# A change to a kernel

A Trainium2 kernel in raw Bass. Each change is traced through the code before it is run; then its result is given, and at the end why.

## The kernel

This version passes the check below. Lines that stand in the diff are not repeated here, as marked.

~~~python
from contextlib import ExitStack
import concourse.bass as bass
from concourse import mybir
F32 = mybir.dt.float32
F32R = mybir.dt.float32r
I32 = mybir.dt.int32
ALU = mybir.AluOpType
ACT = mybir.ActivationFunctionType
AX = mybir.AxisListType
ENG = mybir.EngineType
def cond_resid_kernel(nc, x, idx, w0, Wg, Wu, Wd, A_in, B_all, A_down, out):
    S, C, D = x.shape
    N, R2, BW = B_all.shape
    R = R2 // 2
    I = Wg.shape[1]
    P = 128
    SG = P // C
    G = S // SG
    K = D // P
    CH = 512
    NC = I // CH
    T = CH // P
    KK = NC * T
# ... lines 24 to 29 stand in the diff
            return ctx.enter_context(nc.sbuf_tensor(name, shape, dt))
        def sem(name):
            return ctx.enter_context(nc.semaphore(name))
        def bank(name):
            return ctx.enter_context(nc.psum_tensor(name, [P, 512], F32))
        idx_i = sb("idx_i", [P, S], I32)
        idx_f = sb("idx_f", [P, G, SG])
        own = sb("own", [P, 2 * SG])
        idx_own = sb("idx_own", [P, G])
        n_row = sb("n_row", [P, N])
        act_warm = sb("act_warm", [P, 1])
        onehot = sb("onehot", [P, G, N])
        idx_sel = sb("idx_sel", [P, G, SG])
        ident = sb("ident", [P, P])
# ... lines 44 to 49 stand in the diff
        xT = sb("xT", [P, G, 4, P])
        xs_hi = sb("xs_hi", [P, 2, 4, P], F32R)
        xs_lo = sb("xs_lo", [P, 2, 4, P], F32R)
        a_raw = sb("a_raw", [P, 2, N, K, R])
        a_grp = sb("a_grp", [P, 2, K, 2, SG, R])
        xa = sb("xa", [P, 2, 2, SG, 2, R])
        w_raw = sb("w_raw", [P, NC, 2, K, CH])
        w_hi = sb("w_hi", [P, 2, K, I], F32R)
        w_lo = sb("w_lo", [P, 2, K, I], F32R)
        row = sb("row", [P, 1], I32)
        row_bit = sb("row_bit", [P, 1], I32)
        is_lo = sb("is_lo", [P, 1])
        sign_lo = sb("sign_lo", [P, 1])
        b_raw = sb("b_raw", [P, 2, 2 * I])
        bd_raw = sb("bd_raw", [P, 2, D])
# ... lines 65 to 71 stand in the diff
        h = sb("h", [P, 2, T, P])
        hT_hi = sb("hT_hi", [P, 2, T, P], F32R)
        hT_lo = sb("hT_lo", [P, 2, T, P], F32R)
        xd = sb("xd", [P, SG, 2, R])
        xd_hi = sb("xd_hi", [P, P], F32R)
        xd_lo = sb("xd_lo", [P, P], F32R)
        out_sb = sb("out_sb", [P, 2, D])
        gate_ps = [bank(f"gate_ps{i}") for i in range(2)]
        up_ps = [bank(f"up_ps{i}") for i in range(2)]
        y_ps = [bank(f"y_ps{i}") for i in range(2)]
        hT_ps = bank("hT_ps")
        side_ps = bank("side_ps")
        def l0_at(g):
            return (gate_ps[g] if g < 2 else side_ps)[:, 0:D]
        def x1T_at(g):
            return (up_ps[g] if g < 2 else side_ps)[:, D:D + K * P]
        def a_at(g):
            return (y_ps[g] if g < 2 else side_ps)[:, 0:2 * LR]
        def xaT_at(g):
            return (hT_ps, side_ps)[min(g, 1)][:, D:D + 2 * P]
        idx_in = sem("idx_in")
        w0_in = sem("w0_in")
        x_in = [sem(f"x_in{i}") for i in range(G // 2)]
        a_in = sem("a_in")
        wg_in = [sem(f"wg_in{c}") for c in range(NC)]
        wu_in = [sem(f"wu_in{c}") for c in range(NC)]
        ad_in = sem("ad_in")
# ... lines 99 to 108 stand in the diff
        consts_ready = sem("consts_ready")
        out_sent = [sem(f"out_sent{i}") for i in range(2)]
        dve_step = sem("dve_step")
# ... lines 112 to 118 stand in the diff
        x1_ready = sem("x1_ready")
        x1T_done = sem("x1T_done")
        x1T_ready = sem("x1T_ready")
        a_grp_ready = sem("a_grp_ready")
        a_done = sem("a_done")
        xa_ready = sem("xa_ready")
        xaT_done = sem("xaT_done")
        xaT_ready = sem("xaT_ready")
        split_hi = sem("split_hi")
# ... lines 128 to 134 stand in the diff
        h_ready = sem("h_ready")
        hT_done = sem("hT_done")
        hT_hi_ready = sem("hT_hi_ready")
        hT_lo_ready = sem("hT_lo_ready")
        down_done = sem("down_done")
        xd_ready = sem("xd_ready")
        xdT_done = sem("xdT_done")
        xd_hi_ready = sem("xd_hi_ready")
        xd_lo_ready = sem("xd_lo_ready")
        y_done = sem("y_done")
        out_ready = sem("out_ready")
# ... lines 146 to 164 stand in the diff
            return slice(LR, LR + D) if g % 2 == 0 else slice(0, D)
        tok = x.rearrange("(g s) c d -> (s c) g d", g=G)
        out_tok = out.rearrange("(g s) c d -> g (s c) d", g=G)
        block = ctx.enter_context(nc.Block())
        def load_x(eng, i):
            eng.dma_start(x_sb[:, 2 * i:2 * i + 2], tok[:, 2 * i:2 * i + 2]).then_inc(x_in[i], 16)
        def load_w(eng, c):
            for m, (W, arrived) in enumerate(((Wg, wg_in), (Wu, wu_in))):
                eng.dma_start(w_raw[:, c, m], W.rearrange("(p k) i -> p k i", k=K)[:, :, c * CH:(c + 1) * CH]
                              ).then_inc(arrived[c], 16)
# ... lines 175 to 181 stand in the diff
                _, ns = nc.values_load_multi_w_load_instructions(
# ... lines 183 to 199 stand in the diff
                    rows = B_all[bass.ds(ns[s], 1), :, 2 * I:BW].rearrange("a r i -> (a r) i")
                    sp.dma_start(bd_raw[s * C:(s + 1) * C, g % 2], rows).then_inc(bd_raw_in[g % 2], 16)
            def store(g):
                sp.wait_ge(out_ready, g + 1)
                sp.dma_start(out_tok[g], out_sb[:, g % 2]).then_inc(out_sent[g % 2], 16)
            gather_b(0)
            gather_b(1)
            for i in range(2, G // 2):
                load_x(sp, i)
            for g in range(G):
                if g + 2 < G:
                    gather_b(g + 2)
                if g >= 2:
                    store(g - 2)
            store(G - 2)
            store(G - 1)
            for b in range(2):
                sp.wait_ge(out_sent[b], 16 * (G // 2))
        @block.gpsimd
        def _(pool):
            pool.memset(ident[:], 0.0).then_inc(ident_step, 1)
# ... lines 221 to 227 stand in the diff
            def adapters(g):
                _, ns = nc.values_load_multi_w_load_instructions(
                    idx_i[0:1, SG * g:SG * (g + 1)], engines=[ENG.Pool], min_val=0, max_val=N - 1,
                    skip_runtime_bounds_check_because="adapter indices are 0..N-1")
                return ns
            def gather_a(g):
                ns = adapters(g)
                if g >= 2:
                    pool.wait_ge(a_done, g - 1)
                for s in range(SG):
                    last = pool.tensor_copy(
                        a_grp[:, g % 2, :, :, s, :],
                        a_raw[:, :, bass.ds(ns[s], 1), :, :].rearrange("p m a k r -> p k (m a) r"))
# ... lines 241 to 256 stand in the diff
            gather_a(2)
            for g in range(G):
                gather_ad(g)
                if g + 3 < G:
# ... lines 261 to 279 stand in the diff
                               ACT.Copy).then_inc(x1T_ready, 1)
            def xaT_out(g):
                act.wait_ge(xaT_done, g + 1)
                act.activation(xT[:, g, K:K + 2], xaT_at(g).rearrange("p (m t) -> p m t", m=2),
                               ACT.Copy).then_inc(xaT_ready, 1)
            def weight_hi(i):
# ... lines 286 to 324 stand in the diff
                    act.wait_ge(h_ready, q - 1)
                act.activation(sg[:, q % 2], gate_ps[q % 2][:], ACT.Silu).then_inc(silu_ready, 1)
            def hidden_hi(q):
                act.wait_ge(hT_done, q + 1)
                if q >= 2:
                    act.wait_ge(down_done, q - 1)
                act.activation(hT_hi[:, q % 2], hT_ps[:].rearrange("p (t n) -> p t n", t=T),
                               ACT.Copy).then_inc(hT_hi_ready, 1)
            def rank_hi(g):
                act.wait_ge(xdT_done, g + 1)
                if g + 3 < G:
                    act.wait_ge(xaT_done, g + 4)
                if g >= 1:
                    act.wait_ge(y_done, g)
                act.activation(xd_hi[:], side_ps[:, 0:P], ACT.Copy).then_inc(xd_hi_ready, 1)
            for q in range(Q + 1):
                g, c = q // NC, q % NC
                if q < Q:
                    silu(q)
                if q >= 1:
                    hidden_hi(q - 1)
                if c == 0 and g + 1 < G:
                    group_hi(g + 1)
                if c == 1 and g >= 1:
# ... lines 349 to 372 stand in the diff
                if g >= 4:
                    pe.wait_ge(xd_lo_ready, g - 3)
                pe.matmul(l0_at(g), w0_diag[:, g].rearrange("p s c -> p (s c)"), x_sb[:, g],
                          start=True, stop=True).then_inc(l0_done, 1)
            def x1_turn(g):
                if g == 0:
                    pe.wait_ge(ident_ready, 1)
                pe.wait_ge(x1_ready, g + 1)
                for k in range(K):
                    mm = pe.transpose(x1T_at(g)[:, k * P:(k + 1) * P], x1[:, g, k], ident[:])
                mm.then_inc(x1T_done, 1)
            def rank_in(g):
                pe.wait_ge(x1T_ready, g + 1)
                pe.wait_ge(a_grp_ready, g + 1)
                for k in range(K):
                    mm = pe.matmul(a_at(g), xT[:, g, k],
                                   a_grp[:, g % 2, k].rearrange("p m s r -> p (m s r)"),
                                   start=(k == 0), stop=(k == K - 1))
                mm.then_inc(a_done, 1)
            def xa_turn(g):
                pe.wait_ge(xa_ready, g + 1)
                for m in range(2):
# ... lines 395 to 419 stand in the diff
                g, c = q // NC, q % NC
                if c == 0:
                    pe.wait_ge(xs_hi_ready, g + 1)
# ... lines 423 to 433 stand in the diff
                    pe.wait_ge(xaT_ready, 1)
                else:
                    pe.wait_ge(hT_hi_ready, q)
                    pe.wait_ge(hT_lo_ready, q)
                for t in range(T):
                    mm = pe.transpose(hT_ps[:, t * P:(t + 1) * P], h[:, q % 2, t], ident[:])
                mm.then_inc(hT_done, 1)
# ... lines 441 to 447 stand in the diff
                    pe.wait_ge(split_hi, WD_SPLIT[c])
                    pe.wait_ge(split_lo, WD_SPLIT[c])
                pe.wait_ge(hT_hi_ready, q + 1)
                pe.wait_ge(hT_lo_ready, q + 1)
                at = 0 if g % 2 == 0 else LR
                ps = y_ps[g % 2][:, 0:LR + D]
                for t in range(T):
                    kk = c * T + t
                    hi, lo = (wdx[:, l, kk, at:at + LR + D] for l in range(2))
                    pe.matmul(ps, hT_hi[:, q % 2, t], hi, start=(kk == 0), stop=False)
                    pe.matmul(ps, hT_hi[:, q % 2, t], lo, start=False, stop=False)
                    mm = pe.matmul(ps, hT_lo[:, q % 2, t], hi, start=False, stop=(kk == KK - 1))
                mm.then_inc(down_done, 1)
            def rank_turn(g):
                pe.wait_ge(xd_ready, g + 1)
                if g >= 1:
                    pe.wait_ge(xd_lo_ready, g)
                if g + 3 < G:
                    pe.wait_ge(xa_ready, g + 4)
                pe.transpose(side_ps[:, 0:P], xd[:].rearrange("p s l r -> p (s l r)"), ident[:]).then_inc(xdT_done, 1)
            def rank_out(g):
                pe.wait_ge(bd_grp_ready, g + 1)
                pe.wait_ge(xd_hi_ready, g + 1)
                pe.wait_ge(xd_lo_ready, g + 1)
                ps = y_ps[g % 2][:, out_cols(g)]
# ... lines 473 to 479 stand in the diff
                    gate(q)
                if q >= 1:
                    hidden_turn(q - 1)
                if c == 0 and n < G:
                    l0(n)
                if c == 1 and g >= 1:
                    rank_turn(g - 1)
                if c == 1 and n < G:
                    xa_turn(n)
                if q < Q:
                    up(q)
                if c == 0 and n < G:
                    x1_turn(n)
                if c == 1 and g >= 1:
                    rank_out(g - 1)
                if q >= 1:
                    down(q - 1)
                if c == 0 and n < G:
                    rank_in(n)
            rank_turn(G - 1)
            rank_out(G - 1)
        @block.vector
        def _(dve):
            steps = 0
            def chain(ins):
                nonlocal steps
# ... lines 506 to 511 stand in the diff
            chain(dve.memset(own[:], 0.0))
# ... lines 513 to 518 stand in the diff
            chain(dve.tensor_tensor(idx_sel[:], idx_f[:], own_g, ALU.mult))
# ... lines 520 to 539 stand in the diff
                                  ALU.add).then_inc(x1_ready, 1)
            def xa_place(g):
                dve.wait_ge(a_done, g + 1)
                if g >= 2:
                    dve.wait_ge(xaT_done, g - 1)
                dve.tensor_tensor(
                    xa[:, g % 2].rearrange("p m s l r -> p (m s) l r"),
                    a_at(g).rearrange("p (j r) -> p j r", r=R).unsqueeze(2)
                    .to_broadcast([P, 2 * SG, 2, R]),
                    own[:].unsqueeze(2).unsqueeze(3).to_broadcast([P, 2 * SG, 2, R]), ALU.mult).then_inc(xa_ready, 1)
            def weight_lo(i):
# ... lines 551 to 584 stand in the diff
                                  hT_hi[:, q % 2].bitcast(F32), ALU.subtract).then_inc(hT_lo_ready, 1)
            def hidden(q):
                dve.wait_ge(silu_ready, q + 1)
                dve.wait_ge(up_done, q + 1)
                if q >= 2:
                    dve.wait_ge(hT_done, q - 1)
                dve.tensor_tensor(h[:, q % 2], up_ps[q % 2][:].rearrange("n (p t) -> n t p", t=T),
                                  sg[:, q % 2].rearrange("n (p t) -> n t p", t=T), ALU.mult).then_inc(h_ready, 1)
            def rank_place(g):
                dve.wait_ge(down_done, NC * (g + 1))
                if g >= 1:
                    dve.wait_ge(xdT_done, g)
                dve.tensor_tensor(
                    xd[:], y_ps[g % 2][:, rank_cols(g)].rearrange("p (s r) -> p s r", s=SG).unsqueeze(2)
                    .to_broadcast([P, SG, 2, R]),
                    own[:, 0:SG].unsqueeze(2).unsqueeze(3).to_broadcast([P, SG, 2, R]), ALU.mult).then_inc(xd_ready, 1)
            def rank_lo(g):
                dve.wait_ge(xd_hi_ready, g + 1)
                if g + 3 < G:
                    dve.wait_ge(xaT_ready, g + 4)
                dve.tensor_tensor(xd_lo[:], side_ps[:, 0:P], xd_hi[:].bitcast(F32), ALU.subtract).then_inc(xd_lo_ready, 1)
            def final(g):
                dve.wait_ge(y_done, g + 1)
                if g >= 2:
                    dve.wait_ge(out_sent[g % 2], 16 * (g // 2))
                dve.tensor_tensor(by_tile(out_sb[:, g % 2]), by_tile(y_ps[g % 2][:, out_cols(g)]), x1[:, g],
                                  ALU.add).then_inc(out_ready, 1)
            for q in range(Q + 1):
                g, c = q // NC, q % NC
                n = g + 2
                if c == 1 and g >= 1:
                    rank_place(g - 1)
                if c == 0 and n < G:
                    x1_add(n)
                if q >= 1:
                    hidden_lo(q - 1)
                if c == 1 and g >= 1:
# ... lines 622 to 640 stand in the diff
            rank_place(G - 1)
            rank_lo(G - 1)
            final(G - 1)
def kernel(x, itok_B_0_7, L0_cond_weights, L1_cond_Wg, L1_cond_Wu, L1_cond_Wd, L1_cond_Ag, L1_cond_Bg,
           L1_cond_Au, L1_cond_Bu, L1_cond_Ad, L1_cond_Bd):
    import numpy as _np
    import concourse.bacc as _bacc
    from concourse import mybir as _mybir
    from concourse.bass_utils import run_bass_kernel_spmd as _run
    P, T = 128, 4
    N, D, R = L1_cond_Ag.shape
    I = L1_cond_Ad.shape[1]
    a_in = _np.stack([L1_cond_Ag, L1_cond_Au]).reshape(2, N, P, D // P, R).transpose(2, 0, 1, 3, 4)
    a_down = _np.reshape(L1_cond_Ad, (N, I // (P * T), P, T, R)).transpose(2, 0, 1, 3, 4).reshape(P, N, I // P, R)
    w0 = _np.transpose(L0_cond_weights, (1, 2, 0))
    C = w0.shape[0]
    b_all = _np.concatenate([L1_cond_Bg, L1_cond_Bu, L1_cond_Bd], axis=2)
    data = {
        "x": x, "idx": itok_B_0_7, "w0": _np.concatenate([w0] * (P // C)),
        "Wg": L1_cond_Wg, "Wu": L1_cond_Wu, "Wd": L1_cond_Wd, "A_in": a_in,
        "B_all": _np.concatenate([b_all, b_all], axis=1), "A_down": a_down,
    }
    nc = _bacc.Bacc("TRN2", target_bir_lowering=False, num_devices=1)
    arrays, args = {}, []
    for name, a in data.items():
        a = _np.ascontiguousarray(a)
        arrays[f"in_{name}"] = a
        args.append(nc.dram_tensor(f"in_{name}", a.shape, _mybir.dt.from_np(a.dtype), kind="ExternalInput").ap())
    args.append(nc.dram_tensor("out_dram", x.shape, _mybir.dt.float32, kind="ExternalOutput").ap())
    cond_resid_kernel(nc, *args)
    r = _run(nc, [arrays], core_ids=[0])
    return r.results[0]["out_dram"]
~~~

## The check

Each version is built for the chip and then run in the instruction-level simulator with its race detector on. The run must end, and the outputs must be finite and agree with the reference within bounds. A version can fail by a data race, a semaphore race, a deadlock, NaN or inf, wrong values, a read of memory that it has not written, or a refusal by the build. The simulator fills memory that was never written with NaN and refuses most reads of bytes that still belong to an earlier tile.

## Change 1, to the kernel above

~~~diff
--- before.py
+++ after.py
@@ -24,6 +24,7 @@
     Q = G * NC
     LR = SG * R
     WX = 2 * LR + D
+    WARM = 14
     assert 2 * LR == P and SG * C == P and 2 * R == C and BW == 2 * I + D
     with ExitStack() as ctx:
         def sb(name, shape, dt=F32):
@@ -44,6 +45,7 @@
         w0_rep = sb("w0_rep", [P, C, N])
         w0_prod = sb("w0_prod", [P, 2, C, N])
         w0_own = sb("w0_own", [P, G, C])
+        pe_warm = sb("pe_warm", [P, P])
         w0_diag = sb("w0_diag", [P, G, SG, C])
         x_sb = sb("x_sb", [P, G, D])
         x1 = sb("x1", [P, G, K, P])
@@ -65,7 +67,7 @@
         b_grp = sb("b_grp", [P, 2, 2 * I], F32R)
         bd_grp = sb("bd_grp", [P, 2, D], F32R)
         ad_raw = sb("ad_raw", [P, N, KK, R])
-        ad_hl = sb("ad_hl", [P, N, 2, KK, R], F32R)
+        ad_grp = sb("ad_grp", [P, 2, KK, SG, R])
         wd_raw = sb("wd_raw", [P, NC, T, D])
         wdx = sb("wdx", [P, 2, KK, WX], F32R)
         sg = sb("sg", [P, 2, CH])
@@ -99,10 +101,8 @@
         wd_in = [sem(f"wd_in{c}") for c in range(NC)]
         b_raw_in = [sem(f"b_raw_in{i}") for i in range(2)]
         bd_raw_in = [sem(f"bd_raw_in{i}") for i in range(2)]
-        b_gate_hi_ready = sem("b_gate_hi_ready")
-        b_gate_ready = sem("b_gate_ready")
-        b_up_hi_ready = sem("b_up_hi_ready")
-        b_up_ready = sem("b_up_ready")
+        b_hi_ready = sem("b_hi_ready")
+        b_ready = sem("b_ready")
         bd_hi_ready = sem("bd_hi_ready")
         bd_grp_ready = sem("bd_grp_ready")
         row_ready = sem("row_ready")
@@ -112,7 +112,7 @@
         ident_step = sem("ident_step")
         ident_ready = sem("ident_ready")
         n_row_ready = sem("n_row_ready")
-        diag_zeroed = sem("diag_zeroed")
+        warm_ready = sem("warm_ready")
         w0_own_ready = sem("w0_own_ready")
         diag_ready = sem("diag_ready")
         l0_done = sem("l0_done")
@@ -128,7 +128,11 @@
         split_lo = sem("split_lo")
         xs_hi_ready = sem("xs_hi_ready")
         xs_lo_ready = sem("xs_lo_ready")
+        x1_hi_ready = sem("x1_hi_ready")
+        x1_lo_ready = sem("x1_lo_ready")
         ad_grp_ready = sem("ad_grp_ready")
+        ad_hi_ready = sem("ad_hi_ready")
+        ad_lo_ready = sem("ad_lo_ready")
         gate_done = sem("gate_done")
         up_done = sem("up_done")
         silu_ready = sem("silu_ready")
@@ -146,19 +150,23 @@
         def w_chunk(mat, c, arrived):
             cols = slice(c * CH, (c + 1) * CH)
             return (w_raw[:, c, mat], w_hi[:, mat, :, cols], w_lo[:, mat, :, cols], (arrived, 16))
+        def b_part(tile, c):
+            return tile.rearrange("p (m i) -> p m i", m=2)[:, :, c * CH:(c + 1) * CH]
         WD = slice(LR, LR + D)
+        OWN = [(0, 1), (1, 2), (2, 4), (4, 6), (6, 8)]
         splits = [
             w_chunk(0, 0, wg_in[0]),
             w_chunk(1, 0, wu_in[0]),
-            (ad_raw[:], ad_hl[:, :, 0], ad_hl[:, :, 1], (ad_in, 16)),
             w_chunk(0, 1, wg_in[1]),
             w_chunk(1, 1, wu_in[1]),
             (wd_raw[:, 0], wdx[:, 0, 0:T, WD], wdx[:, 1, 0:T, WD], (wd_in[0], 16)),
             (wd_raw[:, 1], wdx[:, 0, T:KK, WD], wdx[:, 1, T:KK, WD], (wd_in[1], 16)),
         ]
-        W_SPLIT, AD_SPLIT, WD_SPLIT = {(0, 0): 1, (1, 0): 2, (0, 1): 4, (1, 1): 5}, 3, (6, 7)
+        W_SPLIT, WD_SPLIT = {(0, 0): 1, (1, 0): 2, (0, 1): 3, (1, 1): 4}, (5, 6)
         def by_tile(ap):
             return ap.rearrange("q (p k) -> q k p", k=K)
+        def ad_cols(g):
+            return slice(0, LR) if g % 2 == 0 else slice(LR + D, WX)
         def rank_cols(g):
             return slice(0, LR) if g % 2 == 0 else slice(D, D + LR)
         def out_cols(g):
@@ -175,7 +183,7 @@
         @block.sync
         def _(sp):
             sp.dma_start(idx_i[:], idx.partition_broadcast(P)).then_inc(idx_in, 16)
-            sp.dma_start(w0_rep[:], w0).then_inc(w0_in, 16)
+            load_x(sp, 0)
             load_w(sp, 0)
             sp.wait_ge(idx_in, 16)
             def gather_b(g):
@@ -183,17 +191,17 @@
                     idx_i[0:1, SG * g:SG * (g + 1)], engines=[ENG.SP], min_val=0, max_val=N - 1,
                     skip_runtime_bounds_check_because="adapter indices are 0..N-1")
                 if g >= 2:
-                    sp.wait_ge(b_up_ready, g - 1)
+                    sp.wait_ge(b_ready, NC * (g - 1))
                 for s in range(SG):
                     rows = B_all[bass.ds(ns[s], 1), :, 0:2 * I].rearrange("a r i -> (a r) i")
                     sp.dma_start(b_raw[s * C:(s + 1) * C, g % 2], rows).then_inc(b_raw_in[g % 2], 16)
                 if g == 0:
-                    sp.dma_start(ad_raw[:], A_down).then_inc(ad_in, 16)
                     load_x(sp, 1)
                     load_w(sp, 1)
-                    for c in range(NC):
-                        sp.dma_start(wd_raw[:, c].rearrange("p t d -> p (t d)"),
-                                     Wd.rearrange("(c p t) d -> c p (t d)", c=NC, t=T)[c]).then_inc(wd_in[c], 16)
+                    sp.dma_start(ad_raw[:], A_down).then_inc(ad_in, 16)
+                if g < NC:
+                    sp.dma_start(wd_raw[:, g].rearrange("p t d -> p (t d)"),
+                                 Wd.rearrange("(c p t) d -> c p (t d)", c=NC, t=T)[g]).then_inc(wd_in[g], 16)
                 if g >= 2:
                     sp.wait_ge(bd_grp_ready, g - 1)
                 for s in range(SG):
@@ -221,7 +229,6 @@
             pool.wait_ge(ident_step, 1)
             pool.affine_select(out=ident[:], in_=ident[:], compare_op=ALU.not_equal, fill=1.0, base=0,
                                pattern=[[-1, P]], channel_multiplier=1).then_inc(ident_ready, 1)
-            pool.memset(w0_diag[:], 0.0).then_inc(diag_zeroed, 1)
             pool.iota(row[:], pattern=[[0, 1]], base=0, channel_multiplier=1).then_inc(row_ready, 1)
             pool.wait_ge(idx_in, 16)
             pool.wait_ge(a_in, 16)
@@ -241,16 +248,14 @@
                 last.then_inc(a_grp_ready, 1)
             def gather_ad(g):
                 ns = adapters(g)
-                at = 0 if g % 2 == 0 else LR + D
                 if g == 0:
-                    pool.wait_ge(split_hi, AD_SPLIT)
-                    pool.wait_ge(split_lo, AD_SPLIT)
-                if g >= 2:
-                    pool.wait_ge(down_done, NC * (g - 1))
+                    pool.wait_ge(ad_in, 16)
+                if g >= 2:
+                    pool.wait_ge(ad_lo_ready, g - 1)
                 for s in range(SG):
                     last = pool.tensor_copy(
-                        wdx[:, :, :, at + s * R:at + (s + 1) * R].rearrange("p l t r -> p (l t) r"),
-                        ad_hl[:, bass.ds(ns[s], 1)].rearrange("p a l t r -> p (a l t) r"))
+                        ad_grp[:, g % 2, :, s, :],
+                        ad_raw[:, bass.ds(ns[s], 1)].rearrange("p a t r -> p (a t) r"))
                 last.then_inc(ad_grp_ready, 1)
             gather_a(0)
             gather_a(1)
@@ -261,19 +266,10 @@
                     gather_a(g + 3)
         @block.scalar
         def _(act):
-            load_x(act, 0)
+            act.dma_start(w0_rep[:], w0).then_inc(w0_in, 16)
             act.dma_start(a_raw[:], A_in).then_inc(a_in, 16)
             act.wait_ge(n_row_ready, 1)
             act.activation(act_warm[:], n_row[:, 0:1], ACT.Silu)
-            def diagonal(i):
-                if i == 0:
-                    act.wait_ge(diag_zeroed, 1)
-                act.wait_ge(w0_own_ready, i + 1)
-                gs = slice(2 * i, 2 * i + 2)
-                for s in range(SG):
-                    rows = slice(s * C, (s + 1) * C)
-                    last = act.activation(w0_diag[rows, gs, s, :], w0_own[rows, gs, :], ACT.Copy)
-                last.then_inc(diag_ready, 1)
             def x1T_out(g):
                 act.wait_ge(x1T_done, g + 1)
                 act.activation(xT[:, g, 0:K], x1T_at(g).rearrange("p (k t) -> p k t", k=K),
@@ -286,39 +282,47 @@
                 raw, hi, _, (arrived, count) = splits[i]
                 act.wait_ge(arrived, count)
                 act.activation(hi, raw, ACT.Copy).then_inc(split_hi, 1)
+            def x1_hi_first():
+                act.wait_ge(x1T_ready, 1)
+                act.activation(xs_hi[:, 0, 0:K], xT[:, 0, 0:K], ACT.Copy).then_inc(x1_hi_ready, 1)
             def group_hi(g):
                 act.wait_ge(x1T_ready, g + 1)
                 act.wait_ge(xaT_ready, g + 1)
                 if g >= 2:
                     act.wait_ge(up_done, NC * (g - 1))
-                act.activation(xs_hi[:, g % 2], xT[:, g], ACT.Copy).then_inc(xs_hi_ready, 1)
-            def b_hi(g, mat):
+                k = slice(K, K + 2) if g == 0 else slice(0, K + 2)
+                act.activation(xs_hi[:, g % 2, k], xT[:, g, k], ACT.Copy).then_inc(xs_hi_ready, 1)
+            def b_hi(g, c):
                 act.wait_ge(b_raw_in[g % 2], 16 * SG * (g // 2 + 1))
                 if g == 0:
                     act.wait_ge(consts_ready, 2)
                 if g >= 2:
-                    act.wait_ge((gate_done, up_done)[mat], NC * (g - 1))
-                cols = slice(mat * I, (mat + 1) * I)
-                act.activation(b_grp[:, g % 2, cols], b_raw[:, g % 2, cols], ACT.Copy, scale=sign_lo[:]
-                               ).then_inc((b_gate_hi_ready, b_up_hi_ready)[mat], 1)
+                    act.wait_ge(up_done, NC * (g - 2) + c + 1)
+                act.activation(b_part(b_grp[:, g % 2], c), b_part(b_raw[:, g % 2], c), ACT.Copy, scale=sign_lo[:]
+                               ).then_inc(b_hi_ready, 1)
+            def ad_hi(g):
+                act.wait_ge(ad_grp_ready, g + 1)
+                if g >= 2:
+                    act.wait_ge(down_done, NC * (g - 1))
+                act.activation(wdx[:, 0, :, ad_cols(g)], ad_grp[:, g % 2].rearrange("p t s r -> p t (s r)"),
+                               ACT.Copy).then_inc(ad_hi_ready, 1)
             def bd_hi(g):
                 act.wait_ge(bd_raw_in[g % 2], 16 * SG * (g // 2 + 1))
                 if g >= 2:
                     act.wait_ge(y_done, g - 1)
                 act.activation(bd_grp[:, g % 2], bd_raw[:, g % 2], ACT.Copy, scale=sign_lo[:]).then_inc(bd_hi_ready, 1)
-            diagonal(0)
+            x1T_out(0)
+            x1_hi_first()
             weight_hi(0)
-            x1T_out(0)
             x1T_out(1)
-            diagonal(1)
+            xaT_out(0)
+            group_hi(0)
             weight_hi(1)
-            xaT_out(0)
             xaT_out(1)
-            group_hi(0)
-            for mat in range(2):
-                b_hi(0, mat)
-            for i in (2, 3, 4):
-                weight_hi(i)
+            b_hi(0, 0)
+            weight_hi(2)
+            weight_hi(3)
+            b_hi(0, 1)
             def silu(q):
                 act.wait_ge(gate_done, q + 1)
                 if q >= 2:
@@ -349,24 +353,28 @@
                     rank_hi(g - 1)
                 if c == 1 and g + 2 < G:
                     xaT_out(g + 2)
+                if q == 0:
+                    ad_hi(0)
                 if q in (0, 1):
-                    weight_hi(5 + q)
+                    weight_hi(4 + q)
                 if q == 1:
                     bd_hi(0)
                 if q < Q and g + 1 < G:
                     b_hi(g + 1, c)
                 if c == 1 and g + 1 < G:
+                    ad_hi(g + 1)
+                if c == 1 and g + 1 < G:
                     bd_hi(g + 1)
                 if c == 0 and g + 2 < G:
                     x1T_out(g + 2)
-                if c == 1 and g in (1, 3):
-                    diagonal((g + 3) // 2)
             rank_hi(G - 1)
         @block.tensor
         def _(pe):
             def l0(g):
+                batch = [first for first, _ in OWN]
+                if g in batch:
+                    pe.wait_ge(diag_ready, batch.index(g) + 1)
                 if g % 2 == 0:
-                    pe.wait_ge(diag_ready, g // 2 + 1)
                     pe.wait_ge(x_in[g // 2], 16)
                 if g >= 2:
                     pe.wait_ge(xaT_ready, g)
@@ -395,25 +403,25 @@
                     mm = pe.transpose(xaT_at(g)[:, m * P:(m + 1) * P],
                                       xa[:, g % 2, m].rearrange("p s l r -> p (s l r)"), ident[:])
                 mm.then_inc(xaT_done, 1)
-            for stage in (l0, x1_turn, rank_in, xa_turn):
-                for g in range(2):
-                    stage(g)
-            def half_mlp(q, mat, ps, done):
+            def mlp_part(q, mat, ps):
                 g, c = q // NC, q % NC
                 cols = slice(c * CH, (c + 1) * CH)
                 b = g % 2
                 if g == 0:
                     pe.wait_ge(split_hi, W_SPLIT[mat, c])
+                for k in range(K):
+                    pe.matmul(ps, xs_hi[:, b, k], w_hi[:, mat, k, cols], start=(k == 0), stop=False)
+                    pe.matmul(ps, xs_lo[:, b, k], w_hi[:, mat, k, cols], start=False, stop=False)
+                if g == 0:
                     pe.wait_ge(split_lo, W_SPLIT[mat, c])
                 for k in range(K):
-                    pe.matmul(ps, xs_hi[:, b, k], w_hi[:, mat, k, cols], start=(k == 0), stop=False)
                     pe.matmul(ps, xs_hi[:, b, k], w_lo[:, mat, k, cols], start=False, stop=False)
-                    pe.matmul(ps, xs_lo[:, b, k], w_hi[:, mat, k, cols], start=False, stop=False)
-                if c == 0 and mat == 0:
-                    pe.wait_ge(b_gate_ready, g + 1)
-                if c == 0 and mat == 1:
-                    pe.wait_ge(b_up_ready, g + 1)
-                rows = b_grp[:, b, mat * I + c * CH:mat * I + (c + 1) * CH]
+            def lora_part(q, mat, ps, done):
+                g, c = q // NC, q % NC
+                b = g % 2
+                if mat == 0:
+                    pe.wait_ge(b_ready, q + 1)
+                rows = b_part(b_grp[:, b], c)[:, mat]
                 pe.matmul(ps, xs_hi[:, b, K + mat], rows, start=False, stop=False)
                 pe.matmul(ps, xs_lo[:, b, K + mat], rows, start=False, stop=True).then_inc(done, 1)
             def gate(q):
@@ -423,11 +431,13 @@
                     pe.wait_ge(xs_lo_ready, g + 1)
                 if q >= 2:
                     pe.wait_ge(silu_ready, q - 1)
-                half_mlp(q, 0, gate_ps[q % 2][:], gate_done)
+                mlp_part(q, 0, gate_ps[q % 2][:])
+                lora_part(q, 0, gate_ps[q % 2][:], gate_done)
             def up(q):
                 if q >= 2:
                     pe.wait_ge(h_ready, q - 1)
-                half_mlp(q, 1, up_ps[q % 2][:], up_done)
+                mlp_part(q, 1, up_ps[q % 2][:])
+                lora_part(q, 1, up_ps[q % 2][:], up_done)
             def hidden_turn(q):
                 pe.wait_ge(h_ready, q + 1)
                 if q == 0:
@@ -441,7 +451,7 @@
             def down(q):
                 g, c = q // NC, q % NC
                 if c == 0:
-                    pe.wait_ge(ad_grp_ready, g + 1)
+                    pe.wait_ge(ad_lo_ready, g + 1)
                     if g >= 2:
                         pe.wait_ge(out_ready, g - 1)
                 if g == 0:
@@ -473,7 +483,29 @@
                 pe.matmul(ps, xd_hi[:], bd_grp[:, g % 2], start=False, stop=False, skip_group_check=True)
                 pe.matmul(ps, xd_lo[:], bd_grp[:, g % 2], start=False, stop=True,
                           skip_group_check=True).then_inc(y_done, 1)
-            for q in range(Q + 1):
+            pe.wait_ge(warm_ready, 1)
+            for _ in range(WARM):
+                pe.matmul(side_ps[:, 0:P], pe_warm[:], pe_warm[:], start=True, stop=True)
+            l0(0)
+            x1_turn(0)
+            l0(1)
+            rank_in(0)
+            pe.wait_ge(x1_hi_ready, 1)
+            pe.wait_ge(x1_lo_ready, 1)
+            mlp_part(0, 0, gate_ps[0][:])
+            x1_turn(1)
+            xa_turn(0)
+            mlp_part(0, 1, up_ps[0][:])
+            rank_in(1)
+            xa_turn(1)
+            pe.wait_ge(xs_hi_ready, 1)
+            pe.wait_ge(xs_lo_ready, 1)
+            lora_part(0, 0, gate_ps[0][:], gate_done)
+            lora_part(0, 1, up_ps[0][:], up_done)
+            l0(2)
+            x1_turn(2)
+            rank_in(2)
+            for q in range(1, Q + 1):
                 g, c = q // NC, q % NC
                 n = g + 2
                 if q < Q:
@@ -506,6 +538,7 @@
                 steps += 1
                 ins.then_inc(dve_step, 1)
                 dve.wait_ge(dve_step, steps)
+            dve.memset(pe_warm[:], 0.0).then_inc(warm_ready, 1)
             for n in range(N):
                 last = dve.memset(n_row[:, n:n + 1], float(n))
             last.then_inc(n_row_ready, 1)
@@ -513,6 +546,10 @@
             for s in range(SG):
                 last = dve.memset(own[s * C:(s + 1) * C, s:2 * SG:SG], 1.0)
             chain(last)
+            dve.wait_ge(row_ready, 1)
+            chain(dve.tensor_scalar(row_bit[:], row[:], R, None, ALU.bitwise_and))
+            dve.tensor_scalar(is_lo[:], row_bit[:], 1.0 / R, None, ALU.mult).then_inc(consts_ready, 1)
+            dve.tensor_scalar(sign_lo[:], row_bit[:], -2.0 / R, 1.0, ALU.mult, ALU.add).then_inc(consts_ready, 1)
             dve.wait_ge(idx_in, 16)
             chain(dve.tensor_copy(idx_f[:].rearrange("p g s -> p (g s)"), idx_i[:]))
             own_g = own[:, 0:SG].unsqueeze(1).to_broadcast([P, G, SG])
@@ -520,20 +557,23 @@
             chain(dve.tensor_reduce(idx_own[:], idx_sel[:], AX.X, ALU.add))
             chain(dve.tensor_tensor(onehot[:], idx_own[:].unsqueeze(2).to_broadcast([P, G, N]),
                                     n_row[:].unsqueeze(1).to_broadcast([P, G, N]), ALU.is_equal))
-            dve.wait_ge(row_ready, 1)
-            chain(dve.tensor_scalar(row_bit[:], row[:], R, None, ALU.bitwise_and))
-            dve.tensor_scalar(is_lo[:], row_bit[:], 1.0 / R, None, ALU.mult).then_inc(consts_ready, 1)
-            dve.tensor_scalar(sign_lo[:], row_bit[:], -2.0 / R, 1.0, ALU.mult, ALU.add).then_inc(consts_ready, 1)
             dve.wait_ge(w0_in, 16)
             def own_weights(i):
+                first, end = OWN[i]
                 if i >= 1:
                     dve.wait_ge(w0_own_ready, i)
-                for j in range(2):
+                for g in range(first, end):
                     last = dve.tensor_tensor(
-                        w0_prod[:, j], w0_rep[:],
-                        onehot[:, 2 * i + j].unsqueeze(1).to_broadcast([P, C, N]), ALU.mult)
+                        w0_prod[:, g - first], w0_rep[:],
+                        onehot[:, g].unsqueeze(1).to_broadcast([P, C, N]), ALU.mult)
                 chain(last)
-                dve.tensor_reduce(w0_own[:, 2 * i:2 * i + 2], w0_prod[:], AX.X, ALU.add).then_inc(w0_own_ready, 1)
+                gs = slice(first, end)
+                dve.tensor_reduce(w0_own[:, gs], w0_prod[:, 0:end - first], AX.X, ALU.add).then_inc(w0_own_ready, 1)
+                dve.wait_ge(w0_own_ready, i + 1)
+                shape = [P, end - first, SG, C]
+                dve.tensor_tensor(w0_diag[:, gs], w0_own[:, gs].unsqueeze(2).to_broadcast(shape),
+                                  own[:, 0:SG].unsqueeze(1).unsqueeze(3).to_broadcast(shape),
+                                  ALU.mult).then_inc(diag_ready, 1)
             def x1_add(g):
                 dve.wait_ge(l0_done, g + 1)
                 dve.tensor_tensor(x1[:, g], by_tile(l0_at(g)), by_tile(x_sb[:, g]),
@@ -551,34 +591,44 @@
                 raw, hi, lo, _ = splits[i]
                 dve.wait_ge(split_hi, i + 1)
                 dve.tensor_tensor(lo, raw, hi.bitcast(F32), ALU.subtract).then_inc(split_lo, 1)
-            def b_lo(g, mat):
-                dve.wait_ge((b_gate_hi_ready, b_up_hi_ready)[mat], g + 1)
-                rows = b_grp[:, g % 2, mat * I:(mat + 1) * I]
-                dve.scalar_tensor_tensor(out=rows, in0=b_raw[:, g % 2, mat * I:(mat + 1) * I], scalar=is_lo[:],
-                                         in1=rows.bitcast(F32), op0=ALU.mult, op1=ALU.add
-                                         ).then_inc((b_gate_ready, b_up_ready)[mat], 1)
+            def b_lo(g, c):
+                dve.wait_ge(b_hi_ready, NC * g + c + 1)
+                rows = b_part(b_grp[:, g % 2], c)
+                dve.scalar_tensor_tensor(out=rows, in0=b_part(b_raw[:, g % 2], c), scalar=is_lo[:],
+                                         in1=rows.bitcast(F32), op0=ALU.mult, op1=ALU.add).then_inc(b_ready, 1)
+            def ad_lo(g):
+                dve.wait_ge(ad_hi_ready, g + 1)
+                dve.tensor_tensor(wdx[:, 1, :, ad_cols(g)], ad_grp[:, g % 2].rearrange("p t s r -> p t (s r)"),
+                                  wdx[:, 0, :, ad_cols(g)].bitcast(F32), ALU.subtract).then_inc(ad_lo_ready, 1)
             def bd_lo(g):
                 dve.wait_ge(bd_hi_ready, g + 1)
                 dve.scalar_tensor_tensor(out=bd_grp[:, g % 2], in0=bd_raw[:, g % 2], scalar=is_lo[:],
                                          in1=bd_grp[:, g % 2].bitcast(F32), op0=ALU.mult, op1=ALU.add
                                          ).then_inc(bd_grp_ready, 1)
+            def x1_lo_first():
+                dve.wait_ge(x1_hi_ready, 1)
+                dve.tensor_tensor(xs_lo[:, 0, 0:K], xT[:, 0, 0:K], xs_hi[:, 0, 0:K].bitcast(F32),
+                                  ALU.subtract).then_inc(x1_lo_ready, 1)
             def group_lo(g):
                 dve.wait_ge(xs_hi_ready, g + 1)
-                dve.tensor_tensor(xs_lo[:, g % 2], xT[:, g], xs_hi[:, g % 2].bitcast(F32),
+                k = slice(K, K + 2) if g == 0 else slice(0, K + 2)
+                dve.tensor_tensor(xs_lo[:, g % 2, k], xT[:, g, k], xs_hi[:, g % 2, k].bitcast(F32),
                                   ALU.subtract).then_inc(xs_lo_ready, 1)
             own_weights(0)
             x1_add(0)
+            own_weights(1)
+            x1_lo_first()
             x1_add(1)
-            own_weights(1)
             weight_lo(0)
             xa_place(0)
-            xa_place(1)
             weight_lo(1)
             group_lo(0)
-            for mat in range(2):
-                b_lo(0, mat)
-            for i in (2, 3, 4):
-                weight_lo(i)
+            xa_place(1)
+            b_lo(0, 0)
+            own_weights(2)
+            weight_lo(2)
+            weight_lo(3)
+            b_lo(0, 1)
             def hidden_lo(q):
                 dve.wait_ge(hT_hi_ready, q + 1)
                 dve.tensor_tensor(hT_lo[:, q % 2], hT_ps[:].rearrange("p (t n) -> p t n", t=T),
@@ -622,19 +672,22 @@
                     rank_lo(g - 1)
                 if q < Q:
                     hidden(q)
-                if c == 1 and g in (1, 3):
-                    own_weights((g + 3) // 2)
                 if c == 1 and g >= 1:
                     final(g - 1)
                 if c == 0 and g + 1 < G:
                     group_lo(g + 1)
+                if q == 0:
+                    ad_lo(0)
                 if q in (0, 1):
-                    weight_lo(5 + q)
+                    weight_lo(4 + q)
                 if q == 1:
                     bd_lo(0)
                 if q < Q and g + 1 < G:
                     b_lo(g + 1, c)
+                if c == 0 and g in (1, 3):
+                    own_weights((g + 5) // 2)
                 if c == 1 and g + 1 < G:
+                    ad_lo(g + 1)
                     bd_lo(g + 1)
                 if c == 0 and n < G:
                     xa_place(n)
~~~

### Trace

1. The hunks, in order.
- `WARM = 14`; new `pe_warm`; `ad_hl` becomes `ad_grp`.
- Semaphores: four b_gate/b_up ones become `b_hi_ready`, `b_ready`; `diag_zeroed` goes; `warm_ready`, `x1_hi_ready`, `x1_lo_ready`, `ad_hi_ready`, `ad_lo_ready` arrive.
- `b_part`, `OWN`, `ad_cols` are added; `splits` loses its A_down entry.
- SP: load order, b_raw and wd loads. Pool: no diag memset; gathers into `ad_grp`.
- ACT: w0 load, `diagonal` removed, `x1_hi_first`, `ad_hi`, `b_hi` by chunk, new prologue.
- PE: warm matmuls, `mlp_part`/`lora_part`, prologue replacing trip q=0.
- DVE: `pe_warm`, earlier consts, `own_weights` by batch plus diagonal, `b_lo`, `ad_lo`, `x1_lo_first`, new order.

2. Sizes. SG=4, R=16, C=32, LR=64. `l0_at` and `x1T_at` fit one bank with D=256, K=2; `OWN` ends at 8, so G=8. Two weight chunks give I=1024, NC=2, T=4, KK=8, Q=16, WX=384. Space: `ad_grp` 4096 B plus `pe_warm` 512 B is added; `ad_hl` at 1024·N bytes leaves. Growth is at most about 4 KiB. The large buffers come to about 193 KB, plus about 1188 bytes per N for the N-sized ones. Against the 208 KiB usable, space closes for N up to about 15; from N=9 the change shrinks the total anyway.

3. Warm matmuls: is `pe_warm` written first? `dve.memset(pe_warm[:], 0.0).then_inc(warm_ready, 1)` against `pe.wait_ge(warm_ready, 1)`. Yes. They write `side_ps[:, 0:P]`, which has no reader until l0(2) overwrites columns 0:256 with `start=True`.

4. Diagonal. Is every byte of `w0_diag` written now that the memset is gone? The product `w0_own[p,g,c] * own[p,s]` covers [P, n, SG, C], off-diagonal zeros included. `own` was chained, and `dve.wait_ge(w0_own_ready, i + 1)` orders the reduce, as the Trainium skill requires on VectorE (a same-engine read after write needs a semaphore). Three free dimensions are what `xa_place` already uses. `w0_prod` slots are `g - first`, 0..1, and reuse is held by `w0_own_ready >= i`. Batches: l0(0) waits 1, l0(1) 2, l0(2) 3, l0(4) 4, l0(6) 5. In-loop calls: g=1 gives index 3 at q=2, before l0(4) at q=4; g=3 gives index 4 at q=6, before l0(6) at q=8. Closed.

5. PE prologue deadlock, by hand.
- l0(0), then x1_turn(0) on x1_ready 1 (DVE x1_add(0)); l0(1) on diag_ready 2 (DVE own_weights(1), next). rank_in(0) needs x1T_ready 1, ACT's first work, and a_grp_ready 1, which has no PE dependence.
- x1_hi_first and x1_lo_first follow. mlp_part(0,0) needs splits 1: weight_hi(0) is next on ACT; on DVE x1_add(1) needs only l0_done 2, already issued, then weight_lo(0).
- x1_turn(1) releases x1T_out(1). xa_turn(0) needs xa_place(0), whose a_done 1 came from rank_in(0). That frees xaT_out(0), group_hi(0), weight_hi(1), then weight_lo(1); mlp_part(0,1) gets splits 2.
- rank_in(1) gives a_done 2; group_lo(0) then xa_place(1) run; xa_turn(1) gives xaT_done 2, ACT xaT_out(1), b_hi(0,0), DVE b_lo(0,0); lora_part sees `b_ready` 1.
- l0(2) needs own_weights(2), after b_lo(0,0), and xaT_ready 2. x1_turn(2) needs x1_add(2), reached after weight_lo(2), weight_lo(3), b_lo(0,1); their ACT halves need only DMAs and, for b_hi(0,1), consts_ready 2, which b_hi(0,0) has already waited for.
- rank_in(2) needs x1T_out(2). ACT gets there after silu(0), group_hi(1), ad_hi(0), weight_hi(4), b_hi(1,0). ad_hi(0) needs gather_ad(0), behind gather_a(2), which waits a_done 1. No cycle.

6. PSUM banks in the prologue. mlp_part(0,0) overwrites gate_ps[0], read by x1_add(0): x1_turn(0) waited x1_ready. mlp_part(0,1) overwrites up_ps[0], read by x1T_out(0): rank_in(0) waited x1T_ready. l0(2) overwrites part of side_ps, read by xaT_out(1): xaT_ready 2 is waited. rank_in(2) at side_ps 0:128 follows x1_ready 3 and x1T_ready 3. y_ps[0] and y_ps[1] are protected by xa_ready, hT_ps by `pe.wait_ge(xaT_ready, 1)`.

7. Could another `start=True` clear bits under the open gate and up groups? The Trainium skill's PSUM page says such a clear covers its whole bank. Between mlp_part(0,0) and lora_part(0,0) the writes go to up_ps[1], hT_ps, up_ps[0], y_ps[1], side_ps. None hits gate_ps[0]; after mlp_part(0,1) none hits up_ps[0]. The sums survive.

8. xs split. For g=0, K columns come from the `_first` pair and columns 2:4 from group_hi/lo(0); PE reads 0:2 meanwhile, which is disjoint. lora waits xs_hi_ready and xs_lo_ready. group_hi(2) waits up_done 2, past both chunks of group 0.

9. b chunks. b_lo order is (0,0),(0,1), then (g+1,c) at trip q: count q+3. Trip q waits q+1; for q=2 that is the third, (1,0). Correct. b_hi(2,0) waits up_done 1, b_hi(2,1) waits 2: the reader of that half is done. `gather_b(2)` waits b_ready 2, both halves of group 0; gather_b(3) waits 4. up's lora follows gate's wait on the same queue.

10. A_down. gather_ad(2) reuses slot 0 after ad_lo_ready 1. ad_hi(2), at q=3, waits down_done 2, the last reader of columns 0:64 from group 0; PE does that down at q=2. ad_lo follows ad_hi, so both wdx layers are protected. Group 1 writes 320:384, outside 0:320 that group 0 reads. Pool before gather_ad(2) sits at gather_a(4), on a_done 3, from the prologue's rank_in(2). Last: ad_hi(7) at q=13 waits down_done 12, PE trip 12. Counters advance in g order on both engines.

11. Split numbers: list order gives 1,2,3,4 for W and 5,6 for WD; weight_hi(4+q) runs at q=0,1; down(0) waits 5, down(1) waits 6. wd loads use `g < NC`, one per chunk. Stale names: no printed line uses `ad_hl`, `AD_SPLIT` or `diag_zeroed`.

12. Moved reads. `row_bit` waits row_ready, whose Pool predecessors wait only on ident_step. ACT waits consts_ready 2 before using sign_lo, and DVE's is_lo use is behind b_hi_ready. w0_rep and x_sb keep w0_in and x_in[0] from their new queues.

13. Weighing: nothing found stays open. The riskiest access is mlp_part(0,1) writing up_ps[0] while ACT works on x1T; `pe.wait_ge(x1T_ready, g + 1)` in rank_in(0) closes it. The open accumulations come next and are closed by bank. The forecast is that the version passes.

Verdict before the run: it passes the check (chance of passing: 88 in 100).

### Result

The version passed the check.

## Why change 1 passed

A near version deadlocked:

~~~text
DeadlockException: Deadlock detected!
simulate(): machine quiescent with 27 timeline(s) still parked — deadlock:
  core 0 I-1124: parked on SemWait { wait: SyncWait { sync_type: semaphore, id: 140, ant_name: Some("xaT_done"), wait_mode: sem_ge_imm, wait_value: Some(2), wait_reg: None }, receive_overhead_ns: 8 }
  core 0 I-1455: parked on SemWait { wait: SyncWait { sync_type: semaphore, id: 119, ant_name: Some("b_ready"), wait_mode: sem_ge_imm, wait_value: Some(1), wait_reg: None }, receive_overhead_ns: 29 }
[cut]
~~~

From that version to this one:

~~~diff
--- before.py
+++ after.py
@@ -498,8 +498,8 @@
             mlp_part(0, 1, up_ps[0][:])
             rank_in(1)
+            xa_turn(1)
             pe.wait_ge(xs_hi_ready, 1)
             pe.wait_ge(xs_lo_ready, 1)
             lora_part(0, 0, gate_ps[0][:], gate_done)
-            xa_turn(1)
             lora_part(0, 1, up_ps[0][:], up_done)
             l0(2)
~~~

The easiest place to break is PE's new prologue, because ACT and DVE each work through one fixed order. ACT runs `xaT_out(1)` before `b_hi(0, 0)`, and `xaT_out(1)` begins with `act.wait_ge(xaT_done, g + 1)`, that is 2. Only `xa_turn(1)` brings `xaT_done` to 2. On the other side, `lora_part(0, 0, ...)` starts with `pe.wait_ge(b_ready, q + 1)`, that is 1. That increment comes from `b_lo(0, 0)`, which waits on the `b_hi_ready` of `b_hi(0, 0)`.

So PE must issue `xa_turn(1)` before the first `lora_part`, and here `xa_turn(1)` stands directly after `rank_in(1)`. Its own needs lie earlier on every queue: `xa_place(1)` precedes `b_lo(0, 0)` on DVE and waits for `a_done` 2 from `rank_in(1)`.

The near version put `xa_turn(1)` after `lora_part(0, 0, ...)`. Its message shows both ends: I-1124 parked on `xaT_done` 2, likely ACT in `xaT_out(1)`, and I-1455 parked on `b_ready` 1, likely PE in that `lora_part`. Each waits for work queued behind the other. The deciding rule comes from the code: a queue stopped at a wait cannot reach the increment behind it.

On a chip. No chip run of this version is shown, and a pass in the simulator leaves that open.

The trace in hindsight. The forecast was right. Step 5 decided it: "xa_turn(1) gives xaT_done 2, ACT xaT_out(1), b_hi(0,0), DVE b_lo(0,0); lora_part sees `b_ready` 1" is the chain that the near version breaks.

Step 2 is false in "from N=9 the change shrinks the total anyway": `ad_grp` adds 4096 bytes and `pe_warm` 512, while `ad_hl` takes away 1024 per N, so shrinking already starts at N=5. No other false step was found.

The build settles the space doubt in step 2, where N is not printed. The run settles, for the simulator, the open accumulations of step 7 and the bank reuse of step 6.

To carry over. When a prologue is hand-interleaved across engines, list each queue's order and check that every wait's increment is issued before the point where its producer's own queue would be blocked by this one.
